# A change to a kernel

A Trainium2 kernel in Tile for eight cores. Each change is traced through the code before it is run; then its result is given, and at the end why.

## The inputs

From the reference program:

~~~python
kernel_name = 'mk_perceiver_d1_seqx_r2_fb670f'
~~~

The reference program's inputs, by name, type and shape, before any split over the cores:

~~~text
x: bfloat16 [8, 64, 512]
ctx_1024: bfloat16 [8, 1601, 512]
L0_xattn_Wq: bfloat16 [512, 512]
L0_xattn_bq: bfloat16 [512]
L0_xattn_Wk: bfloat16 [512, 512]
L0_xattn_bk: bfloat16 [512]
L0_xattn_Wv: bfloat16 [512, 512]
L0_xattn_bv: bfloat16 [512]
L0_attn_Wq: bfloat16 [512, 512]
L0_attn_Wk: bfloat16 [512, 512]
L0_attn_Wv: bfloat16 [512, 512]
L0_attn_gq: bfloat16 [32]
L0_attn_gk: bfloat16 [32]
L0_attn_Wo: bfloat16 [512, 512]
L0_attn_bo: bfloat16 [512]
L0_attn_ln_w: bfloat16 [512]
L0_attn_ln_b: bfloat16 [512]
L0_ffn_gate_w: bfloat16 [8, 512]
L0_ffn_w_gate: bfloat16 [8, 256, 512]
L0_ffn_w_up: bfloat16 [8, 256, 512]
L0_ffn_w_down: bfloat16 [8, 512, 256]
~~~

## The kernel

This version passes the check below. Parts that the changes do not touch are left out, as marked.

~~~python
import numpy as np
import ml_dtypes
import concourse.tile as tile
from concourse import mybir
BF = mybir.dt.bfloat16
F32 = mybir.dt.float32
ACT = mybir.ActivationFunctionType
ALU = mybir.AluOpType
AX = mybir.AxisListType
_ALL = ("core_a", "core_b", "hbm")
D = 512
T = 64
LN_EPS = 1e-5
SCALE = 1.0 / float(np.sqrt(512.0))
GROUPS = [list(range(8))]
W = (6, 1, 2, 1, 1, 1, 1, 1, 1, 1, 1)
LN_EXP = "natural_log_exp_and_others"
def input_shard_spec():
    return {
        "x": (_ALL, None, None),
        "ctx_1024": (_ALL, None, None),
        "L0_ffn_w_gate": (_ALL, None, None),
        "L0_ffn_w_up": (_ALL, None, None),
        "L0_ffn_w_down": (_ALL, None, None),
    }
def _consts():
    i = np.arange(128)
    ident = (i[:, None] == i[None, :]).astype(np.float32)
    swap = ((i[:, None] ^ 64) == i[None, :]).astype(np.float32)
    blk = ((i[:, None] // 32) == (i[None, :] // 32)).astype(np.float32)
    stack = ((i[:, None] % 64) == np.arange(64)[None, :]).astype(np.float32)
    rank = np.tile(np.arange(8, 0, -1, dtype=np.float32), (128, 1))
    tgt = 8.0 - (2.0 * np.arange(4)[None, :] + (i[:, None] // 64))
    return np.concatenate([ident, swap, blk, stack, rank, tgt], axis=1)
def kernel(tc: tile.TileContext, ins: dict, outs: list) -> None:
    nc = tc.nc
    PE, DVE, SC, GP, SP = nc.tensor, nc.vector, nc.scalar, nc.gpsimd, nc.sync
    mm = PE.matmul
# ... lines 39 to 45 left out
    ):
        xgu = wp.tile([128, 8, 4, D], BF, name="xgu")
        xwd = [wp.tile([128, 8, D], BF, name="xwd%d" % ic) for ic in range(2)]
        fin = sp.tile([128, 8, 256], BF, name="fin")
        ET = mybir.EngineType
# ... lines 51 to 55 left out
        ):
            wz = wp.tile([128, 512], BF, name="wz")
            GP.memset(wz[:], 0.0)
            SC.preload_act_table_set(LN_EXP)
            x_sb = wp.tile([T, D], BF, name="x_sb")
            SP.dma_start(out=x_sb[:], in_=x_d)
            cst = wp.tile([128, cst_np.shape[1]], BF, name="cst")
            SC.dma_start(out=cst[:], in_=cst_dram[:, :])
            def wload(key, name):
                t = wp.tile([128, 4, D], BF, name=name)
                SP.dma_start(out=t[:], in_=ins[key][:, :].rearrange("(c p) e -> p c e", p=128))
                return t
            wk_x = wload("L0_xattn_Wk", "wk_x")
            wq_x = wload("L0_xattn_Wq", "wq_x")
            ctxN = wp.tile([128, 12, D], BF, name="ctxN")
            ctx_v = ctx_d[0:1536, :].rearrange("(p j) d -> p j d", j=12)
            ctxL = wp.tile([34, 2, D], BF, name="ctxL")
# ... lines 73 to 76 left out
            SP.dma_start(out=ctxN[:, 8:12, :], in_=ctx_v[:, 8:12, :])
            wv_x = wload("L0_xattn_Wv", "wv_x")
            wq_a = wload("L0_attn_Wq", "wq_a")
            wk_a = wload("L0_attn_Wk", "wk_a")
            wg_n = wp.tile([128, 2, D], BF, name="wg_n")
            SP.dma_start(out=wg_n[:], in_=ins["L0_ffn_w_gate"][0].rearrange("(c p) h -> p c h", p=128))
            wu_n = wp.tile([128, 2, D], BF, name="wu_n")
            SP.dma_start(out=wu_n[:], in_=ins["L0_ffn_w_up"][0].rearrange("(c p) h -> p c h", p=128))
            wd_n = wp.tile([128, 4, 256], BF, name="wd_n")
            SP.dma_start(out=wd_n[:], in_=ins["L0_ffn_w_down"][0].rearrange("(c p) i -> p c i", p=128))
            wv_a = wload("L0_attn_Wv", "wv_a")
            wo_a = wload("L0_attn_Wo", "wo_a")
            gw_n = wp.tile([8, D], BF, name="gw_n")
            SP.dma_start(out=gw_n[:], in_=ins["L0_ffn_gate_w"][:, :])
            def row(key):
                t = wp.tile([1, D], BF, name="row_" + key)
                GP.dma_start(out=t[:], in_=ins[key][:].unsqueeze(0))
                return t
            bq = row("L0_xattn_bq")
            lnr = wp.tile([8, 128], BF, name="lnr")
            GP.dma_start(out=lnr[0:4, :], in_=ins["L0_attn_ln_b"][:].rearrange("(c p) -> c p", p=128))
            GP.dma_start(out=lnr[4:8, :], in_=ins["L0_attn_ln_w"][:].rearrange("(c p) -> c p", p=128))
            bv = row("L0_xattn_bv")
            gqk = wp.tile([32, 2], BF, name="gqk")
            GP.dma_start(out=gqk[:, 0:1], in_=ins["L0_attn_gq"][:].unsqueeze(1))
            GP.dma_start(out=gqk[:, 1:2], in_=ins["L0_attn_gk"][:].unsqueeze(1))
            bo = row("L0_attn_bo")
            ident = cst[:, 0:128]
            swap = cst[:, 128:256]
            blk = cst[:, 256:384]
# ... lines 107 to 110 left out
            def const(shape, dt, val, name, eng=DVE):
                t = wp.tile(shape, dt, name=name)
                eng.memset(t[:], val)
                return t
# ... lines 115 to 122 left out
            GP.memset(neg1[:, 0:3], -60000.0)
            lnbw = const([128, 4, 33], BF, 0.0, "lnbw", GP)
            sm = const([33, T], BF, 0.0, "sm", GP)
            def after(cur, prev):
                if prev is not None:
                    tc.add_manual_dep(
                        cur.ins,
                        prev.ins.name,
                        mybir.DependencyInfo(mybir.DependencyClass.NoSync, mybir.DependencyReason.DATA),
                        reason="order on the engine",
                    )
                return cur
            def evac(out, in_, eng):
                if eng == "v":
                    return DVE.tensor_copy(out, in_)
                return SC.copy(out, in_)
            wgu = wp.tile([128, 4, D], BF, name="wgu")
            wd = wp.tile([128, 2, D], BF, name="wd")
# ... lines 141 to 144 left out
            ):
                junk = pb.tile([128, D], F32, name="junk")
                def warm(n, cols=512):
                    for _ in range(n):
                        mm(junk[:, 0:cols], wz[:, 0:128], wz[:, 0:cols], start=True, stop=True)
                warm(W[0])
                st = sp.tile([T, 6], F32, name="ln0_st")
                mv0 = sp.tile([T, 2], F32, name="ln0_mv")
                DVE.bn_stats(out=st[:], in_=x_sb[:])
                DVE.bn_aggr(out=mv0[:], in_=st[:])
                xtp = ptr.tile([128, 4, T], BF, name="tr")
                for c in range(4):
                    PE.transpose(xtp[:, c, :], x_sb[:, c * 128 : (c + 1) * 128], id64)
                xT = sp.tile([128, 4, T], BF, name="xT")
                r0 = sp.tile([T, 1], F32, name="r0")
# ... lines 160 to 162 left out
                xn = sp.tile([T, D], BF, name="xn")
                DVE.tensor_scalar(xn[:], x_sb[:], mv0[:, 0:1], r0[:], op0=ALU.subtract, op1=ALU.mult)
                warm(W[1])
                ps = ptr.tile([128, 4, T], BF, name="tr")
                for c in range(4):
                    PE.transpose(ps[:, c, :], xn[:, c * 128 : (c + 1) * 128], id64)
                xnT = sp.tile([128, 4, T], BF, name="xnT")
                evac(xnT[:], ps[:], "v")
                wkT = wp.tile([128, 4, D], BF, name="wkT")
                for ep in range(2):
                    ps = ptr.tile([128, 2, 4, 128], BF, name="tr")
# ... lines 174 to 178 left out
                qps = pa.tile([128, 4, T], F32, name="a")
# ... lines 180 to 185 left out
                qT = sp.tile([128, 4, T], BF, name="qT")
                evac(qT[:], qps[:], "v")
                q2ps = pa.tile([128, 4, T], F32, name="a")
# ... lines 189 to 195 left out
                q2T = sp.tile([128, 4, T], BF, name="q2T")
                evac(q2T[:], q2ps[:], "v")
                NB = (512, 290)
                ctxT = [wp.tile([128, 4, 2, NB[g]], BF, name="ctxT%d" % g) for g in range(2)]
                m16 = sp.tile([128, 2], BF, name="m16")
                nm = sp.tile([128, 2], F32, name="nm")
                lsum = sp.tile([128, 2], F32, name="lsum")
                O = [sp.tile([128, D], BF, name="O%d" % g) for g in range(2)]
                swg = sp.tile([128, 2, T], BF, name="swg")
                wgt = sp.tile([128, 2], F32, name="wgt")
                P = [sp.tile([128, NB[g]], BF, name="P%d" % g) for g in range(2)]
                PT = [sp.tile([128, 4 - g, 128], BF, name="PT%d" % g) for g in range(2)]
                Ls = {}
                opss = {}
                def ctx_tr(g, jj, eng):
                    j0 = 8 * g + 2 * jj
                    ps = ptr.tile([128, 2, 4, 128], BF, name="tr")
                    for j in range(2):
                        for dc in range(4):
                            PE.transpose(ps[:, j, dc, :], ctxN[:, j0 + j, dc * 128 : (dc + 1) * 128], ident)
                    h, p0 = (jj // 2, (jj % 2) * 256) if g == 0 else (jj, 0)
                    dst = ctxT[g][:, :, h, p0 : p0 + 256].rearrange("p c (j s) -> p j c s", j=2)
                    evac(dst, ps[:], eng)
                def tail_tr(eng):
                    ps = ptr.tile([128, 2, 4, 34], BF, name="tr")
                    for h in range(2):
                        for dc in range(4):
                            PE.transpose(ps[:, h, dc, :], ctxL[:, h, dc * 128 : (dc + 1) * 128], cst[0:34, 0:34])
                    evac(ctxT[1][:, :, :, 256:290].rearrange("p c h s -> p h c s"), ps[:], eng)
                def logits(g):
                    n = NB[g]
                    L = pb.tile([128, D], F32, name="L%d" % g)
                    Ls[g] = L
                    for k in range(4):
                        for h in range(2):
                            tail = g == 1 and h == 1
                            mm(
                                L[64 * h : 64 * h + 64, 0:n],
                                q2T[:, k, :],
                                ctxT[g][:, k, h, :],
                                start=k == 0,
                                stop=k == 3 and not tail,
                            )
                            if tail and k == 3:
                                mm(L[64:128, 256:290], ones1[:], neg1[:], start=False, stop=True)
                def soft(g):
                    L = Ls[g][:, 0 : NB[g]]
                    DVE.tensor_reduce(m16[:, g : g + 1], L, axis=AX.X, op=ALU.max)
                    DVE.tensor_single_scalar(nm[:, g : g + 1], m16[:, g : g + 1], -SCALE, op=ALU.mult)
                    SC.activation(
                        P[g][:], L, ACT.Exp, bias=nm[:, g : g + 1], scale=SCALE, accum_out=lsum[:, g : g + 1]
                    )
                def ptrans(g):
                    nj, nf = 4 - g, NB[g] // 128
                    ps = ptr.tile([128, nj, 128], BF, name="tr")
                    for j in range(nf):
                        PE.transpose(ps[:, j, :], P[g][:, j * 128 : (j + 1) * 128], ident)
                    if g == 1:
                        PE.transpose(ps[0:34, 2, :], P[1][:, 256:290], ident)
                        DVE.tensor_copy(PT[1][0:34, 2, :], ps[0:34, 2, :])
                    DVE.tensor_copy(PT[g][:, 0:nf, :], ps[:, 0:nf, :])
                def pv(g, halves):
                    nj, w = 4 - g, D // halves
                    opss[g] = [
                        pb.tile([128, w], F32, name="O0p" if g == 0 else "L%d" % u) for u in range(halves)
                    ]
                    for u in range(halves):
                        for j in range(nj):
                            for h in range(2):
                                cs = slice(u * w, (u + 1) * w)
                                if g == 0:
                                    lhs, rhs = PT[0][:, j, 64 * h : 64 * h + 64], ctxN[:, 4 * h + j, cs]
                                elif j < 2:
                                    lhs, rhs = PT[1][:, j, 64 * h : 64 * h + 64], ctxN[:, 8 + 2 * h + j, cs]
                                else:
                                    lhs, rhs = PT[1][0:34, 2, 64 * h : 64 * h + 64], ctxL[:, h, cs]
                                mm(
                                    opss[g][u][64 * h : 64 * h + 64, :], lhs, rhs, start=j == 0, stop=j == nj - 1
                                )
# ... lines 275 to 279 left out
                lps = pa.tile([128, 8], BF, name="a")
                PE.transpose(lps[:], lnr[:], cst[0:8, 0:8])
                lnc = wp.tile([128, 4], F32, name="lnc")
# ... lines 283 to 287 left out
                logits(0)
                logits(1)
                soft(0)
                soft(1)
                mx = sp.tile([128, 1], BF, name="mx")
                DVE.tensor_tensor(mx[:], m16[:, 0:1], m16[:, 1:2], op=ALU.max)
                warm(W[3])
                ptrans(0)
                oth = pa.tile([128, 1], F32, name="a")
                mm(oth[:], swap, mx[:], start=True, stop=True)
                Mx = sp.tile([128, 1], F32, name="Mx")
                DVE.tensor_tensor(Mx[:], oth[:], mx[:], op=ALU.max)
                nM = sp.tile([128, 1], F32, name="nM")
                DVE.tensor_single_scalar(nM[:], Mx[:], -SCALE, op=ALU.mult)
                ptrans(1)
                ah = sp.tile([128, 2], F32, name="ah")
                SC.activation(ah[:], m16[:], ACT.Exp, bias=nM[:], scale=SCALE)
                al = sp.tile([128, 2], F32, name="al")
                DVE.tensor_tensor(al[:], ah[:], lsum[:], op=ALU.mult)
                Jf = wp.tile([128, 128], F32, name="Jf")
                GP.tensor_tensor(Jf[:], ident, swap, op=ALU.add)
                lt = pa.tile([128, 2], F32, name="a")
                pv(0, 1)
                mm(lt[:], Jf[:], al[:], start=True, stop=True)
                pv(1, 2)
                lr = sp.tile([128, 1], F32, name="lr")
                w2s = [wp.tile([128, 4, D], BF, name="w2_%d" % n) for n in range(2)]
                def scale_w(n, k, eng):
                    w = (wq_a, wk_a)[n]
                    if eng == "v":
                        DVE.tensor_scalar(w2s[n][:, k, :], w[:, k, :], lnc[:, k : k + 1], None, op0=ALU.mult)
                    else:
                        SC.activation(w2s[n][:, k, :], w[:, k, :], ACT.Copy, scale=lnc[:, k : k + 1])
                for k in range(4):
                    scale_w(0, k, "v")
# ... lines 323 to 325 left out
                for g in range(2):
                    DVE.tensor_scalar(swg[:, g, :], stack, wgt[:, g : g + 1], None, op0=ALU.mult)
                SC.copy(O[0][:], opss[0][0][:])
                evac(O[1][:, 0:256], opss[1][0][:], "v")
                evac(O[1][:, 256:512], opss[1][1][:], "s")
                bc = wp.tile([33, 2, D], BF, name="bc")
                def affine(n):
                    bp = ptr.tile([33, D], F32, name="tr")
                    for k in range(4):
                        mm(bp[:], lnbw[:, k, :], (wq_a, wk_a)[n][:, k, :], start=k == 0, stop=k == 3)
                    evac(bc[:, n, :], bp[:], "s")
                def wgu_tr(n, eng, pool):
                    w = (wg_n, wu_n)[n]
                    ps = pool.tile([128, 4, 2, 128], BF, name="tr")
                    for hc in range(4):
                        for ic in range(2):
                            PE.transpose(ps[:, hc, ic, :], w[:, ic, hc * 128 : (hc + 1) * 128], ident)
                    evac(wgu[:, :, n * 256 : (n + 1) * 256], ps[:].rearrange("p a b c -> p a (b c)"), eng)
                wgu_tr(0, "s", ptr)
                oT = sp.tile([128, 4, T], BF, name="oT")
                for u in range(2):
                    otp = ptr.tile([128, 2, T], F32, name="tr")
                    for c in range(2):
                        for g in range(2):
# ... lines 350 to 356 left out
                            )
                    evac(oT[:, 2 * u : 2 * u + 2, :], otp[:], "v")
                wgu_tr(1, "s", ptr)
                for k in range(4):
                    scale_w(1, k, "v")
                x1p = []
                for u in range(2):
                    t = pa.tile([128, 2, T], F32, name="a") if u else ptr.tile([128, 2, T], F32, name="tr")
# ... lines 365 to 373 left out
                x1b = sp.tile([128, 4, T], BF, name="x1b")
                affine(0)
                affine(1)
                evac(x1b[:, 0:2, :], x1p[0][:], "v")
                evac(x1b[:, 2:4, :], x1p[1][:], "v")
            inc_gu = cc.remote_dma_broadcast_einops(
                xgu[:], wgu[:], remote_sem=cc.sems[0], repeat="R p k f -> S p R k f"
            )
            cc.wait_inc(cc.sems[0], inc_gu, acquire=[xgu[:]])
            with (
                tc.psum_pool(name="t2", bufs=2) as ptr,
                tc.psum_pool(name="a2", bufs=2) as pa,
                tc.psum_pool(name="b2", bufs=1) as pb,
            ):
                big = pb.tile([128, 4, D], F32, name="big")
                def warm(n, cols=256):
                    for _ in range(n):
                        mm(big[:, 0, 256 : 256 + cols], wz[:, 0:128], wz[:, 0:cols], start=True, stop=True)
                x1sq = sp.tile([128, 4, T], BF, name="x1sq")
                DVE.tensor_tensor(x1sq[:], x1b[:], x1b[:], op=ALU.mult)
                mps = ptr.tile([128, T], F32, name="tr")
                eps_ = ptr.tile([128, T], F32, name="tr")
                qkp = [pa.tile([128, 2, 2, T], F32, name="a") for _ in range(2)]
                def qk_main(a):
                    for n in range(2):
                        for h in range(2):
                            sl = slice((2 * a + h) * 128, (2 * a + h + 1) * 128)
                            for k in range(4):
                                first = h == 0 and n == 0 and k == 0
                                mm(qkp[a][:, h, n, :], w2s[n][:, k, sl], x1b[:, k, :], start=first, stop=False)
                for k in range(4):
                    mm(mps[:], onesM[:], x1b[:, k, :], start=k == 0, stop=k == 3)
                qk_main(0)
                for k in range(4):
                    mm(eps_[:], onesM[:], x1sq[:, k, :], start=k == 0, stop=k == 3)
                qk_main(1)
                msq = sp.tile([128, T], F32, name="msq")
                SC.activation(msq[:], mps[:], ACT.Square)
                mean = sp.tile([128, T], F32, name="mean")
                DVE.tensor_copy(mean[:], mps[:])
                DVE.tensor_copy(sm[32:33, :], mean[32:33, :])
                var = sp.tile([128, T], F32, name="var")
                DVE.tensor_tensor(var[:], eps_[:], msq[:], op=ALU.subtract)
                DVE.tensor_single_scalar(var[:], var[:], 0.0, op=ALU.max)
                lv = sp.tile([1, T], F32, name="lv")
                SC.activation(lv[:], var[0:1, :], ACT.Ln, scale=1.0 + LN_EPS, bias=eps2[0:1, :])
                SC.activation(sm[0:1, :], lv[:], ACT.Exp, scale=0.5)
                vq = sp.tile([128, T], F32, name="vq")
                DVE.tensor_scalar(vq[:], var[:], 1.0 + LN_EPS, LN_EPS * LN_EPS, op0=ALU.mult, op1=ALU.add)
                for a in range(2):
                    for h in range(2):
                        sl = slice((2 * a + h) * 128, (2 * a + h + 1) * 128)
                        for n in range(2):
                            mm(qkp[a][:, h, n, :], bc[:, n, sl], sm[:], start=False, stop=h == 1 and n == 1)
                xc = sp.tile([128, 4, T], F32, name="xc")
                DVE.tensor_tensor(xc[:], x1b[:], mean[:].unsqueeze(1).to_broadcast([128, 4, T]), op=ALU.subtract)
                flat = [qkp[a][:].rearrange("p a b c -> p (a b c)") for a in range(2)]
                sqs = [sp.tile([128, 4 * T], BF, name="sq%d" % a) for a in range(2)]
                for a in range(2):
                    SC.activation(sqs[a][:], flat[a], ACT.Square)
                rv = sp.tile([128, T], F32, name="rv")
# ... lines 435 to 438 left out
                for a in range(2):
                    ssp = ptr.tile([128, 4 * T], F32, name="tr")
                    mm(ssp[:], blk, sqs[a][:], start=True, stop=True)
                    rn = sp.tile([128, 4 * T], F32, name="rn%d" % a)
# ... lines 443 to 453 left out
                xv = sp.tile([128, 4, T], BF, name="xv")
                DVE.tensor_tensor(xv[:], xc[:], rv[:].unsqueeze(1).to_broadcast([128, 4, T]), op=ALU.mult)
                for a in range(2):
                    qk = sp.tile([128, 2, 2, T], BF, name="qk%d" % a)
                    DVE.tensor_tensor(qk[:].rearrange("p a b c -> p (a b c)"), flat[a], rns[a][:], op=ALU.mult)
                    qks.append(qk)
                R4 = wp.tile([32, 4, 32], BF, name="R4")
                GP.tensor_copy(R4[:], cst[0:32, 0:32].unsqueeze(1).to_broadcast([32, 4, 32]))
                vps = ptr.tile([128, 256], F32, name="tr")
# ... lines 463 to 472 left out
                gkq = ptr.tile([128, D], F32, name="tr")
                gq = sp.tile([128, 4, T], F32, name="gq")
                gk = sp.tile([128, 8], F32, name="gk")
                vg = sp.tile([128, 8, 32], BF, name="vg")
                rs = sp.tile([128, 2, 4, T], BF, name="rs")
                def align(a):
                    for h in range(2):
                        for j in range(4):
                            pr = slice(32 * j, 32 * j + 32)
                            mm(
                                big[64 * h : 64 * h + 64, j, a * T : (a + 1) * T],
                                qks[a][pr, h, 1, :],
                                qks[a][pr, h, 0, :],
                                start=True,
                                stop=True,
                                tile_position=(32 * j, 64 * h),
                            )
                    ez = sp.tile([128, 4, T], F32, name="ez%d" % a)
                    SC.activation(ez[:], big[:, :, a * T : (a + 1) * T], ACT.Exp, bias=sbias[:], scale=-15.0)
                    SC.activation(ez[:], ez[:], ACT.Ln, bias=1.0)
                    return SC.activation(rs[:, a], ez[:], ACT.Exp, scale=-1.0)
                def gates(a):
                    for h in range(2):
                        mm(
                            gkq[64 * h : 64 * h + 64, 256 + 4 * a : 260 + 4 * a],
                            qks[a][:, h, 1, :],
                            GK[:],
                            start=True,
                            stop=True,
                        )
                    mm(
                        gkq[:, 128 * a : 128 * a + 128].rearrange("p (h t) -> p h t", h=2),
                        GQ[:],
                        qks[a][:, :, 0, :],
                        start=True,
                        stop=True,
                    )
                    DVE.tensor_copy(gk[:, 4 * a : 4 * a + 4], gkq[:, 256 + 4 * a : 260 + 4 * a])
                    DVE.tensor_tensor(
                        vg[:, 4 * a : 4 * a + 4, :],
                        vps[:, 128 * a : 128 * a + 128].rearrange("p (j d) -> p j d", d=32),
                        gk[:, 4 * a : 4 * a + 4].unsqueeze(2).to_broadcast([128, 4, 32]),
                        op=ALU.mult,
                    )
                    DVE.tensor_copy(
                        gq[:, 2 * a : 2 * a + 2, :],
                        gkq[:, 128 * a : 128 * a + 128].rearrange("p (h t) -> p h t", h=2),
                    )
                mm(gkq[:, 300:302], R4[:].rearrange("p a b -> p (a b)"), gqk[:], start=True, stop=True)
                gqk32 = wp.tile([128, 2], F32, name="gqk32")
                DVE.tensor_copy(gqk32[:], gkq[:, 300:302])
                GQ = wp.tile([128, 128], BF, name="GQ")
                DVE.tensor_scalar(GQ[:], blk, gqk32[:, 0:1], None, op0=ALU.mult)
                GK = wp.tile([128, 4], BF, name="GK")
                DVE.tensor_scalar(
                    GK[:], blk.rearrange("p (j d) -> p j d", j=4)[:, :, 0], gqk32[:, 1:2], None, op0=ALU.mult
                )
# ... lines 530 to 534 left out
                colT = sp.tile([128, 4, T], BF, name="colT")
                cps = [pa.tile([128, 2, T], F32, name="a") for _ in range(2)]
# ... lines 537 to 548 left out
                x2p = []
                for u in range(2):
                    t = ptr.tile([128, 2, T], F32, name="tr")
                    x2p.append(t)
                    mm(t[:], ident, x1b[:, 2 * u : 2 * u + 2, :], start=True, stop=False)
                    for m in range(2):
                        mm(t[:, m, :], bo[:, (2 * u + m) * 128 : (2 * u + m + 1) * 128], ones1[:], start=False, stop=False)
# ... lines 556 to 560 left out
                x2b = sp.tile([128, 4, T], BF, name="x2b")
                evac(x2b[:, 0:2, :], x2p[0][:], "v")
                evac(x2b[:, 2:4, :], x2p[1][:], "v")
# ... lines 564 to 567 left out
            ):
                mps = ptr.tile([128, T], F32, name="tr")
                for k in range(4):
                    mm(mps[:], onesM[:], x2b[:, k, :], start=k == 0, stop=k == 3)
                xc2 = sp.tile([128, 4, T], BF, name="xc2")
                DVE.tensor_tensor(xc2[:], x2b[:], mps[:].unsqueeze(1).to_broadcast([128, 4, T]), op=ALU.subtract)
                x2sq = sp.tile([128, 4, T], BF, name="x2sq")
                DVE.tensor_tensor(x2sq[:], x2b[:], x2b[:], op=ALU.mult)
                gwT = wp.tile([128, 4, 8], BF, name="gwT")
                ps = ptr.tile([128, 4, 8], BF, name="tr")
                for c in range(4):
                    PE.transpose(ps[:, c, :], gw_n[:, c * 128 : (c + 1) * 128], cst[0:8, 0:8])
                evac(gwT[:], ps[:], "s")
                scp = pa.tile([128, 16], F32, name="a")
                def stat_col(n, s):
                    for h in range(2):
                        for k in range(4):
                            mm(
                                scp[64 * h : 64 * h + 64, n : n + 1], s[:, k, :], onesM[:, 0:1], start=k == 0, stop=k == 3
                            )
# ... lines 588 to 592 left out
                ps = ptr.tile([128, 2, 4, 128], BF, name="tr")
                for ic in range(2):
                    for hc in range(4):
                        PE.transpose(ps[:, ic, hc, :], wd_n[:, hc, ic * 128 : (ic + 1) * 128], ident)
                evac(wd[:], ps[:].rearrange("p a b c -> p a (b c)"), "s")
                for ic in range(2):
                    inc_wd = cc.remote_dma_broadcast_einops(
                        xwd[ic][:], wd[:, ic, :], remote_sem=cc.sems[1 + ic], repeat="R p f -> S p R f"
                    )
                    cc.wait_inc(cc.sems[1 + ic], inc_wd, acquire=[xwd[ic][:]])
                gu = [pb.tile([128, D], F32, name="gu%d" % p) for p in range(4)]
                def gate_up(p):
                    for k in range(4):
                        for h in range(2):
                            mm(
                                gu[p][64 * h : 64 * h + 64, :],
                                xc2[:, k, :],
                                xgu[:, 2 * p + h, k, :],
                                start=k == 0,
                                stop=k == 3,
                            )
                mc = sp.tile([128, 2], F32, name="mc")
                DVE.tensor_copy(mc[:], scp[:, 0:2])
                msq2 = sp.tile([128, 1], F32, name="msq2")
                DVE.tensor_tensor(msq2[:], mc[:, 0:1], mc[:, 0:1], op=ALU.mult)
                v2 = sp.tile([128, 1], F32, name="v2")
# ... lines 619 to 621 left out
                r2h = sp.tile([128, 1], F32, name="r2h")
                GP.tensor_tensor(r2h[:], v2[:], mhalf[:], op=ALU.pow)
                top = sp.tile([128, 1], F32, name="top")
                DVE.tensor_reduce(top[:], scp[:, 8:16], axis=AX.X, op=ALU.max)
                eq = sp.tile([128, 8], F32, name="eq")
                DVE.scalar_tensor_tensor(eq[:], scp[:, 8:16], top[:], rankw, op0=ALU.is_ge, op1=ALU.mult)
                fst = sp.tile([128, 1], F32, name="fst")
                DVE.tensor_reduce(fst[:], eq[:], axis=AX.X, op=ALU.max)
                rw = sp.tile([128, 1], F32, name="rw")
                SC.activation(rw[:], top[:], ACT.Tanh, scale=r2h[:])
                DVE.tensor_scalar(rw[:], rw[:], 1.0, r2h[:], op0=ALU.add, op1=ALU.mult)
                rm = sp.tile([128, 4], F32, name="rm")
                DVE.tensor_scalar(rm[:], tgt, fst[:], rw[:], op0=ALU.is_equal, op1=ALU.mult)
                fp = pa.tile([128, 256], F32, name="a")
                hTs = []
                def down(p):
                    sl_ = sp.tile([128, 256], F32, name="sl%d" % p)
                    SC.activation(sl_[:], gu[p][:, 0:256], ACT.Silu, scale=rm[:, p : p + 1])
                    hh = sp.tile([128, 256], BF, name="hh%d" % p)
# ... lines 641 to 643 left out
                    ps = ptr.tile([128, 2, 128], BF, name="tr")
                    for ic in range(2):
                        PE.transpose(ps[:, ic, :], hh[:, ic * 128 : (ic + 1) * 128], ident)
                    hT = sp.tile([128, 2, 128], BF, name="hT%d" % p)
                    evac(hT[:], ps[:], "v")
                    hTs.append(hT)
                def wdown(p, ic):
                    for e in range(2):
                        for c in range(2):
                            mm(
                                fp[64 * c : 64 * c + 64, :],
                                hTs[p][:, ic, 64 * e : 64 * e + 64],
                                xwd[ic][:, 2 * p + e, 256 * c : 256 * c + 256],
                                start=False,
                                stop=p == 3 and e == 1 and ic == 1,
                            )
# ... lines 660 to 670 left out
                ob = sp.tile([128, 256], BF, name="ob")
# ... lines 672 to 674 left out
                )
                cc.wait_inc(cc.sems[3], inc_f, acquire=[fin[:]])
        for h in range(2):
            SP.dma_start(
# ... lines 679 to 682 left out
~~~

## The check

Each version is built for the chip and then run in the instruction-level simulator with its race detector on. The run must end, and the outputs must be finite and agree with the reference within bounds. A version can fail by a data race, a semaphore race, a deadlock, NaN or inf, wrong values, a read of memory that it has not written, or a refusal by the build. The simulator fills memory that was never written with NaN and refuses most reads of bytes that still belong to an earlier tile. Tile gives a tile its slot at its first write; tiles of one tag take their slots in the order in which the code first writes them, while other ready work may be reordered; a deadlock over slots is found when the kernel is built. The race detector takes semaphore waits and drains, with what follows from them, as order. Queue order serves between TensorE's matmuls and transposes, except in the row-tile case below; on another engine it does not order a compute instruction's write after an earlier compute instruction's read, whatever the distance. It also counts as data races, when nothing orders them, two engines on one PSUM bank and 32-partition quadrant, reads included; two matmuls from different row tiles of one tiling mode into one bank and quadrant; and two Pool instructions in which different Q7 cores both read or both write the same 16 partitions, the cores being counted from each operand's start partition. A wait on an engine's compute instruction covers its earlier compute instructions. Most reads of SBUF or PSUM bytes last written under another tensor's name are refused, padding included.

## Change 1, to the kernel above

~~~diff
--- before.py
+++ after.py
@@ -76,18 +76,18 @@
             SP.dma_start(out=ctxL[:, 1, :], in_=ctx_d[1567:1601, :])
             SP.dma_start(out=ctxN[:, 8:12, :], in_=ctx_v[:, 8:12, :])
             wv_x = wload("L0_xattn_Wv", "wv_x")
-            wq_a = wload("L0_attn_Wq", "wq_a")
-            wk_a = wload("L0_attn_Wk", "wk_a")
             wg_n = wp.tile([128, 2, D], BF, name="wg_n")
             SP.dma_start(out=wg_n[:], in_=ins["L0_ffn_w_gate"][0].rearrange("(c p) h -> p c h", p=128))
             wu_n = wp.tile([128, 2, D], BF, name="wu_n")
             SP.dma_start(out=wu_n[:], in_=ins["L0_ffn_w_up"][0].rearrange("(c p) h -> p c h", p=128))
+            wq_a = wload("L0_attn_Wq", "wq_a")
+            wk_a = wload("L0_attn_Wk", "wk_a")
             wd_n = wp.tile([128, 4, 256], BF, name="wd_n")
             SP.dma_start(out=wd_n[:], in_=ins["L0_ffn_w_down"][0].rearrange("(c p) i -> p c i", p=128))
+            gw_n = wp.tile([8, D], BF, name="gw_n")
+            SP.dma_start(out=gw_n[:], in_=ins["L0_ffn_gate_w"][:, :])
             wv_a = wload("L0_attn_Wv", "wv_a")
             wo_a = wload("L0_attn_Wo", "wo_a")
-            gw_n = wp.tile([8, D], BF, name="gw_n")
-            SP.dma_start(out=gw_n[:], in_=ins["L0_ffn_gate_w"][:, :])
             def row(key):
                 t = wp.tile([1, D], BF, name="row_" + key)
                 GP.dma_start(out=t[:], in_=ins[key][:].unsqueeze(0))
@@ -96,10 +96,10 @@
             lnr = wp.tile([8, 128], BF, name="lnr")
             GP.dma_start(out=lnr[0:4, :], in_=ins["L0_attn_ln_b"][:].rearrange("(c p) -> c p", p=128))
             GP.dma_start(out=lnr[4:8, :], in_=ins["L0_attn_ln_w"][:].rearrange("(c p) -> c p", p=128))
-            bv = row("L0_xattn_bv")
             gqk = wp.tile([32, 2], BF, name="gqk")
             GP.dma_start(out=gqk[:, 0:1], in_=ins["L0_attn_gq"][:].unsqueeze(1))
             GP.dma_start(out=gqk[:, 1:2], in_=ins["L0_attn_gk"][:].unsqueeze(1))
+            bv = row("L0_xattn_bv")
             bo = row("L0_attn_bo")
             ident = cst[:, 0:128]
             swap = cst[:, 128:256]
@@ -122,7 +122,6 @@
             neg1 = const([1, 34], BF, 0.0, "neg1", GP)
             GP.memset(neg1[:, 0:3], -60000.0)
             lnbw = const([128, 4, 33], BF, 0.0, "lnbw", GP)
-            sm = const([33, T], BF, 0.0, "sm", GP)
             def after(cur, prev):
                 if prev is not None:
                     tc.add_manual_dep(
@@ -285,63 +284,85 @@
                 DVE.tensor_single_scalar(lnbw[:, :, 32:33], lps[:, 4:8].unsqueeze(2), -1.0, op=ALU.mult)
                 ctx_tr(1, 0, "v")
                 ctx_tr(1, 1, "v")
+                R4 = wp.tile([32, 4, 32], BF, name="R4")
+                GP.tensor_copy(R4[:], cst[0:32, 0:32].unsqueeze(1).to_broadcast([32, 4, 32]))
+                gps = pa.tile([128, 2], F32, name="a")
+                mm(gps[:], R4[:].rearrange("p a b -> p (a b)"), gqk[:], start=True, stop=True)
+                gqk32 = wp.tile([128, 2], F32, name="gqk32")
+                DVE.tensor_copy(gqk32[:], gps[:])
+                GQ = wp.tile([128, 128], BF, name="GQ")
+                GP.tensor_scalar(GQ[:], blk, gqk32[:, 0:1], None, op0=ALU.mult)
+                GK = wp.tile([128, 4], BF, name="GK")
+                GP.tensor_scalar(
+                    GK[:], blk.rearrange("p (j d) -> p j d", j=4)[:, :, 0], gqk32[:, 1:2], None, op0=ALU.mult
+                )
                 logits(0)
                 logits(1)
+                def wgu_tr(n):
+                    w = (wg_n, wu_n)[n]
+                    ps = ptr.tile([128, 4, 2, 128], BF, name="tr")
+                    for hc in range(4):
+                        for ic in range(2):
+                            PE.transpose(ps[:, hc, ic, :], w[:, ic, hc * 128 : (hc + 1) * 128], ident)
+                    return lambda: evac(
+                        wgu[:, :, n * 256 : (n + 1) * 256], ps[:].rearrange("p a b c -> p a (b c)"), "s"
+                    )
+                w2s = [wp.tile([128, 4, D], BF, name="w2_%d" % n) for n in range(2)]
+                def scale_w(n, k):
+                    w = (wq_a, wk_a)[n]
+                    DVE.tensor_scalar(w2s[n][:, k, :], w[:, k, :], lnc[:, k : k + 1], None, op0=ALU.mult)
+                ev0 = wgu_tr(0)
+                ev1 = wgu_tr(1)
                 soft(0)
                 soft(1)
                 mx = sp.tile([128, 1], BF, name="mx")
                 DVE.tensor_tensor(mx[:], m16[:, 0:1], m16[:, 1:2], op=ALU.max)
-                warm(W[3])
                 ptrans(0)
+                ev0()
                 oth = pa.tile([128, 1], F32, name="a")
                 mm(oth[:], swap, mx[:], start=True, stop=True)
                 Mx = sp.tile([128, 1], F32, name="Mx")
                 DVE.tensor_tensor(Mx[:], oth[:], mx[:], op=ALU.max)
                 nM = sp.tile([128, 1], F32, name="nM")
                 DVE.tensor_single_scalar(nM[:], Mx[:], -SCALE, op=ALU.mult)
-                ptrans(1)
                 ah = sp.tile([128, 2], F32, name="ah")
                 SC.activation(ah[:], m16[:], ACT.Exp, bias=nM[:], scale=SCALE)
+                ev1()
                 al = sp.tile([128, 2], F32, name="al")
                 DVE.tensor_tensor(al[:], ah[:], lsum[:], op=ALU.mult)
                 Jf = wp.tile([128, 128], F32, name="Jf")
                 GP.tensor_tensor(Jf[:], ident, swap, op=ALU.add)
+                pv(0, 1)
+                ptrans(1)
                 lt = pa.tile([128, 2], F32, name="a")
-                pv(0, 1)
                 mm(lt[:], Jf[:], al[:], start=True, stop=True)
                 pv(1, 2)
+                SC.copy(O[0][:], opss[0][0][:])
+                for k in range(4):
+                    scale_w(0, k)
                 lr = sp.tile([128, 1], F32, name="lr")
-                w2s = [wp.tile([128, 4, D], BF, name="w2_%d" % n) for n in range(2)]
-                def scale_w(n, k, eng):
-                    w = (wq_a, wk_a)[n]
-                    if eng == "v":
-                        DVE.tensor_scalar(w2s[n][:, k, :], w[:, k, :], lnc[:, k : k + 1], None, op0=ALU.mult)
-                    else:
-                        SC.activation(w2s[n][:, k, :], w[:, k, :], ACT.Copy, scale=lnc[:, k : k + 1])
-                for k in range(4):
-                    scale_w(0, k, "v")
                 DVE.tensor_reduce(lr[:], lt[:], axis=AX.X, op=ALU.add)
                 DVE.reciprocal(lr[:], lr[:])
                 DVE.tensor_scalar(wgt[:], ah[:], lr[:], None, op0=ALU.mult)
                 for g in range(2):
                     DVE.tensor_scalar(swg[:, g, :], stack, wgt[:, g : g + 1], None, op0=ALU.mult)
-                SC.copy(O[0][:], opss[0][0][:])
                 evac(O[1][:, 0:256], opss[1][0][:], "v")
                 evac(O[1][:, 256:512], opss[1][1][:], "s")
-                bc = wp.tile([33, 2, D], BF, name="bc")
-                def affine(n):
-                    bp = ptr.tile([33, D], F32, name="tr")
-                    for k in range(4):
-                        mm(bp[:], lnbw[:, k, :], (wq_a, wk_a)[n][:, k, :], start=k == 0, stop=k == 3)
-                    evac(bc[:, n, :], bp[:], "s")
-                def wgu_tr(n, eng, pool):
-                    w = (wg_n, wu_n)[n]
-                    ps = pool.tile([128, 4, 2, 128], BF, name="tr")
-                    for hc in range(4):
-                        for ic in range(2):
-                            PE.transpose(ps[:, hc, ic, :], w[:, ic, hc * 128 : (hc + 1) * 128], ident)
-                    evac(wgu[:, :, n * 256 : (n + 1) * 256], ps[:].rearrange("p a b c -> p a (b c)"), eng)
-                wgu_tr(0, "s", ptr)
+                bc = wp.tile([97, D], BF, name="bc")
+                bp = ptr.tile([97, D], F32, name="tr")
+                for k in range(4):
+                    for n in range(2):
+                        mm(
+                            bp[64 * n : 64 * n + 33, :],
+                            lnbw[:, k, :],
+                            (wq_a, wk_a)[n][:, k, :],
+                            start=k == 0,
+                            stop=k == 3,
+                        )
+                for n in range(2):
+                    evac(bc[64 * n : 64 * n + 33, :], bp[64 * n : 64 * n + 33, :], "s")
+                scale_w(1, 0)
+                scale_w(1, 1)
                 oT = sp.tile([128, 4, T], BF, name="oT")
                 for u in range(2):
                     otp = ptr.tile([128, 2, T], F32, name="tr")
@@ -356,9 +377,8 @@
                                 stop=g == 1 and c == 1,
                             )
                     evac(oT[:, 2 * u : 2 * u + 2, :], otp[:], "v")
-                wgu_tr(1, "s", ptr)
-                for k in range(4):
-                    scale_w(1, k, "v")
+                scale_w(1, 2)
+                scale_w(1, 3)
                 x1p = []
                 for u in range(2):
                     t = pa.tile([128, 2, T], F32, name="a") if u else ptr.tile([128, 2, T], F32, name="tr")
@@ -372,8 +392,6 @@
                             sl = slice((2 * u + m) * 128, (2 * u + m + 1) * 128)
                             mm(x1p[u][:, m, :], wv_x[:, k, sl], oT[:, k, :], start=False, stop=k == 3 and m == 1)
                 x1b = sp.tile([128, 4, T], BF, name="x1b")
-                affine(0)
-                affine(1)
                 evac(x1b[:, 0:2, :], x1p[0][:], "v")
                 evac(x1b[:, 2:4, :], x1p[1][:], "v")
             inc_gu = cc.remote_dma_broadcast_einops(
@@ -388,9 +406,10 @@
                 big = pb.tile([128, 4, D], F32, name="big")
                 def warm(n, cols=256):
                     for _ in range(n):
-                        mm(big[:, 0, 256 : 256 + cols], wz[:, 0:128], wz[:, 0:cols], start=True, stop=True)
+                        mm(big[:, 3, 256 : 256 + cols], wz[:, 0:128], wz[:, 0:cols], start=True, stop=True)
                 x1sq = sp.tile([128, 4, T], BF, name="x1sq")
                 DVE.tensor_tensor(x1sq[:], x1b[:], x1b[:], op=ALU.mult)
+                gwp = ptr.tile([128, 4, 8], BF, name="tr")
                 mps = ptr.tile([128, T], F32, name="tr")
                 eps_ = ptr.tile([128, T], F32, name="tr")
                 qkp = [pa.tile([128, 2, 2, T], F32, name="a") for _ in range(2)]
@@ -401,30 +420,48 @@
                             for k in range(4):
                                 first = h == 0 and n == 0 and k == 0
                                 mm(qkp[a][:, h, n, :], w2s[n][:, k, sl], x1b[:, k, :], start=first, stop=False)
+                gwT = wp.tile([128, 4, 8], BF, name="gwT")
+                for c in range(4):
+                    PE.transpose(gwp[:, c, :], gw_n[:, c * 128 : (c + 1) * 128], cst[0:8, 0:8])
                 for k in range(4):
                     mm(mps[:], onesM[:], x1b[:, k, :], start=k == 0, stop=k == 3)
-                qk_main(0)
                 for k in range(4):
                     mm(eps_[:], onesM[:], x1sq[:, k, :], start=k == 0, stop=k == 3)
+                qk_main(0)
                 qk_main(1)
+                evac(gwT[:], gwp[:], "v")
                 msq = sp.tile([128, T], F32, name="msq")
                 SC.activation(msq[:], mps[:], ACT.Square)
-                mean = sp.tile([128, T], F32, name="mean")
-                DVE.tensor_copy(mean[:], mps[:])
-                DVE.tensor_copy(sm[32:33, :], mean[32:33, :])
                 var = sp.tile([128, T], F32, name="var")
                 DVE.tensor_tensor(var[:], eps_[:], msq[:], op=ALU.subtract)
                 DVE.tensor_single_scalar(var[:], var[:], 0.0, op=ALU.max)
-                lv = sp.tile([1, T], F32, name="lv")
-                SC.activation(lv[:], var[0:1, :], ACT.Ln, scale=1.0 + LN_EPS, bias=eps2[0:1, :])
-                SC.activation(sm[0:1, :], lv[:], ACT.Exp, scale=0.5)
+                mean = sp.tile([128, T], F32, name="mean")
+                DVE.tensor_copy(mean[:], mps[:])
+                sm = sp.tile([128, T], BF, name="sm")
+                DVE.tensor_copy(sm[:], mean[:])
+                lv = sp.tile([128, T], F32, name="lv")
+                SC.activation(lv[:], var[:], ACT.Ln, scale=1.0 + LN_EPS, bias=eps2[:])
+                sd = sp.tile([128, T], BF, name="sd")
+                SC.activation(sd[:], lv[:], ACT.Exp, scale=0.5)
                 vq = sp.tile([128, T], F32, name="vq")
                 DVE.tensor_scalar(vq[:], var[:], 1.0 + LN_EPS, LN_EPS * LN_EPS, op0=ALU.mult, op1=ALU.add)
-                for a in range(2):
+                def rank1(a, row0, src, last):
                     for h in range(2):
                         sl = slice((2 * a + h) * 128, (2 * a + h + 1) * 128)
                         for n in range(2):
-                            mm(qkp[a][:, h, n, :], bc[:, n, sl], sm[:], start=False, stop=h == 1 and n == 1)
+                            r = 64 * n + row0
+                            mm(
+                                qkp[a][:, h, n, :],
+                                bc[r : r + 1, sl],
+                                src[r : r + 1, :],
+                                start=False,
+                                stop=last and h == 1 and n == 1,
+                                tile_position=(r, 0),
+                            )
+                for a in range(2):
+                    rank1(a, 32, sm, False)
+                for a in range(2):
+                    rank1(a, 0, sd, True)
                 xc = sp.tile([128, 4, T], F32, name="xc")
                 DVE.tensor_tensor(xc[:], x1b[:], mean[:].unsqueeze(1).to_broadcast([128, 4, T]), op=ALU.subtract)
                 flat = [qkp[a][:].rearrange("p a b c -> p (a b c)") for a in range(2)]
@@ -453,12 +490,25 @@
                     SC.activation(rn[:], rn[:], ACT.Exp, scale=-0.5, bias=lb[:])
                 xv = sp.tile([128, 4, T], BF, name="xv")
                 DVE.tensor_tensor(xv[:], xc[:], rv[:].unsqueeze(1).to_broadcast([128, 4, T]), op=ALU.mult)
-                for a in range(2):
+                wdp = ptr.tile([128, 2, 4, 128], BF, name="tr")
+                for ic in range(2):
+                    for hc in range(4):
+                        PE.transpose(wdp[:, ic, hc, :], wd_n[:, hc, ic * 128 : (ic + 1) * 128], ident)
+                def wd_out(ic):
+                    evac(wd[:, ic, :], wdp[:, ic].rearrange("p b c -> p (b c)"), "v")
+                def norm(a):
                     qk = sp.tile([128, 2, 2, T], BF, name="qk%d" % a)
                     DVE.tensor_tensor(qk[:].rearrange("p a b c -> p (a b c)"), flat[a], rns[a][:], op=ALU.mult)
                     qks.append(qk)
-                R4 = wp.tile([32, 4, 32], BF, name="R4")
-                GP.tensor_copy(R4[:], cst[0:32, 0:32].unsqueeze(1).to_broadcast([32, 4, 32]))
+                wd_out(0)
+                norm(0)
+                wd_out(1)
+                norm(1)
+                for ic in range(2):
+                    inc_wd = cc.remote_dma_broadcast_einops(
+                        xwd[ic][:], wd[:, ic, :], remote_sem=cc.sems[1 + ic], repeat="R p f -> S p R f"
+                    )
+                    cc.wait_inc(cc.sems[1 + ic], inc_wd, acquire=[xwd[ic][:]])
                 vps = ptr.tile([128, 256], F32, name="tr")
                 wv4 = wv_a[:].rearrange("p k (a b f) -> p k b a f", a=2, b=2)
                 for k in range(4):
@@ -518,20 +568,18 @@
                         gq[:, 2 * a : 2 * a + 2, :],
                         gkq[:, 128 * a : 128 * a + 128].rearrange("p (h t) -> p h t", h=2),
                     )
-                mm(gkq[:, 300:302], R4[:].rearrange("p a b -> p (a b)"), gqk[:], start=True, stop=True)
-                gqk32 = wp.tile([128, 2], F32, name="gqk32")
-                DVE.tensor_copy(gqk32[:], gkq[:, 300:302])
-                GQ = wp.tile([128, 128], BF, name="GQ")
-                DVE.tensor_scalar(GQ[:], blk, gqk32[:, 0:1], None, op0=ALU.mult)
-                GK = wp.tile([128, 4], BF, name="GK")
-                DVE.tensor_scalar(
-                    GK[:], blk.rearrange("p (j d) -> p j d", j=4)[:, :, 0], gqk32[:, 1:2], None, op0=ALU.mult
-                )
                 align(0)
                 gates(0)
                 last_sig = align(1)
                 gates(1)
                 after(SC.preload_act_table(ACT.Silu), last_sig)
+                x2p = []
+                for u in range(2):
+                    t = big[:, u, 256:384].rearrange("p (m t) -> p m t", m=2)
+                    x2p.append(t)
+                    mm(t, ident, x1b[:, 2 * u : 2 * u + 2, :], start=True, stop=False)
+                    for m in range(2):
+                        mm(t[:, m, :], bo[:, (2 * u + m) * 128 : (2 * u + m + 1) * 128], ones1[:], start=False, stop=False)
                 colT = sp.tile([128, 4, T], BF, name="colT")
                 cps = [pa.tile([128, 2, T], F32, name="a") for _ in range(2)]
                 for a in range(2):
@@ -546,21 +594,14 @@
                                 tile_position=(64 * h, 32 * j),
                             )
                         DVE.tensor_tensor(colT[:, 2 * a + h, :], cps[h][:, a, :], gq[:, 2 * a + h, :], op=ALU.mult)
-                x2p = []
-                for u in range(2):
-                    t = ptr.tile([128, 2, T], F32, name="tr")
-                    x2p.append(t)
-                    mm(t[:], ident, x1b[:, 2 * u : 2 * u + 2, :], start=True, stop=False)
-                    for m in range(2):
-                        mm(t[:, m, :], bo[:, (2 * u + m) * 128 : (2 * u + m + 1) * 128], ones1[:], start=False, stop=False)
                 for u in range(2):
                     for k in range(4):
                         for m in range(2):
                             sl = slice((2 * u + m) * 128, (2 * u + m + 1) * 128)
                             mm(x2p[u][:, m, :], wo_a[:, k, sl], colT[:, k, :], start=False, stop=k == 3 and m == 1)
                 x2b = sp.tile([128, 4, T], BF, name="x2b")
-                evac(x2b[:, 0:2, :], x2p[0][:], "v")
-                evac(x2b[:, 2:4, :], x2p[1][:], "v")
+                evac(x2b[:, 0:2, :], x2p[0], "v")
+                evac(x2b[:, 2:4, :], x2p[1], "v")
             with (
                 tc.psum_pool(name="t3", bufs=2) as ptr,
                 tc.psum_pool(name="a3", bufs=2) as pa,
@@ -573,11 +614,6 @@
                 DVE.tensor_tensor(xc2[:], x2b[:], mps[:].unsqueeze(1).to_broadcast([128, 4, T]), op=ALU.subtract)
                 x2sq = sp.tile([128, 4, T], BF, name="x2sq")
                 DVE.tensor_tensor(x2sq[:], x2b[:], x2b[:], op=ALU.mult)
-                gwT = wp.tile([128, 4, 8], BF, name="gwT")
-                ps = ptr.tile([128, 4, 8], BF, name="tr")
-                for c in range(4):
-                    PE.transpose(ps[:, c, :], gw_n[:, c * 128 : (c + 1) * 128], cst[0:8, 0:8])
-                evac(gwT[:], ps[:], "s")
                 scp = pa.tile([128, 16], F32, name="a")
                 def stat_col(n, s):
                     for h in range(2):
@@ -590,16 +626,6 @@
                     for k in range(4):
                         mm(scp[64 * h : 64 * h + 64, 8:16], xc2[:, k, :], gwT[:, k, :], start=k == 0, stop=k == 3)
                 stat_col(1, x2sq)
-                ps = ptr.tile([128, 2, 4, 128], BF, name="tr")
-                for ic in range(2):
-                    for hc in range(4):
-                        PE.transpose(ps[:, ic, hc, :], wd_n[:, hc, ic * 128 : (ic + 1) * 128], ident)
-                evac(wd[:], ps[:].rearrange("p a b c -> p a (b c)"), "s")
-                for ic in range(2):
-                    inc_wd = cc.remote_dma_broadcast_einops(
-                        xwd[ic][:], wd[:, ic, :], remote_sem=cc.sems[1 + ic], repeat="R p f -> S p R f"
-                    )
-                    cc.wait_inc(cc.sems[1 + ic], inc_wd, acquire=[xwd[ic][:]])
                 gu = [pb.tile([128, D], F32, name="gu%d" % p) for p in range(4)]
                 def gate_up(p):
                     for k in range(4):
~~~

### Trace

1. Hunks in order.
- SP loads of `wq_a`, `wk_a`, `gw_n` move; the GP loads of `gqk` and `bv` swap.
- The GP memset of `sm` [33, T] goes.
- `R4`, `gps` (tag "a"), `gqk32`, `GQ`, `GK` move into the first phase; GQ and GK go from DVE to GP.
- `wgu_tr` now transposes into tag "tr" and returns its evacuation; two are open at once. `warm(W[3])` goes; `ptrans(1)` follows `pv(0, 1)`.
- `bc` becomes [97, D], fed by one "tr" tile `bp` [97, D].
- Second phase: `warm` moves to bank 3 of `big`; `gwp` joins tag "tr"; `sm` and `sd` become [128, T].
- The K=33 correction matmul becomes `rank1`, with K=1 and `tile_position=(r, 0)`, into `qkp[a]`.
- `wdp` (tag "tr"), `wd_out` and the two wd broadcasts on sems 1 and 2 move into the second phase.
- `x2p` moves to `big[:, u, 256:384]`. The old `gwT` and `wd` blocks leave the third phase.

2. Loads. Each tile keeps its own name. `gqk` is now read by the `gps` matmul, and both column halves are loaded by GP first. The matmul's dependence on the DMAs is tracked by Tile, so the new load order alters timing only.

3. Are GQ and GK legal on GP? `GP.tensor_scalar(GQ[:], blk, gqk32[:, 0:1], ...)` reads `blk` (SBUF, part of `cst`) and `gqk32` (SBUF), and writes SBUF. PSUM is read only by `DVE.tensor_copy(gqk32[:], gps[:])`. All operands start at partition 0, so core k serves the same 16 partitions in each. `gps` gives its "a" slot back after that copy, which needs only `gps` itself. Legal.

4. Can the deferred evacuations deadlock tag "tr"? The pool's size is in left-out lines, so take two slots as the tight case. `wgu_tr(0)` and `wgu_tr(1)` take both; `ptrans(0)` then needs the slot that `ev0()` frees, and `ev0()` is written after it. The copy in `ev0` depends on the `wgu_tr(0)` transposes alone, and nothing on ACT before it (the two Exp of `soft`) waits on `ptrans`. The copy is ready work and may run while `ptrans(0)` waits. The same holds for `ev1` and the tile of `ptrans(1)`. No cycle follows.

5. `pv(1, 2)` writes tags L0 and L1, whose former tiles are last read by `soft(0)` and `soft(1)`; both precede. `pv(0, 1)` uses `PT[0]`, which `ptrans(0)` wrote in full (nf=4). `ptrans(1)` precedes `pv(1, 2)`. Reads are covered.

6. `bp`: for k=0, n=0 writes partitions 0..32 and n=1 writes 64..96, both with start. M=33 reaches quadrants 0-1 and 2-3 respectively, so neither start clears the other's bits. K=128 uses all rows, so there are column tiles only, not row tiles; different column tiles may share the bank. The copies fill `bc` rows 0..32 and 64..96. Rows 33..63 stay unwritten; are they read? `rank1` reads rows r = 64n + 0 and 64n + 32, that is 0, 64, 32, 96. All are written.

7. The second phase's "tr" order is `gwp`, `mps`, `eps_`, with two bufs printed. `eps_` waits for `evac(gwT[:], gwp[:], "v")`, which depends on the `gwp` transposes only. No cycle. `sm` and `sd` are fully written by `DVE.tensor_copy(sm[:], mean[:])` and `SC.activation(sd[:], ...)` before use. A left-out line defines `eps2`; its full-partition shape is not printed.

8. `rank1`, run by hand. `qkp[a]` is [128, 2, 2, 64] F32: 256 × 4 = 1024 bytes per partition, inside one 2 KiB bank. `rank1(0, 32, sm, False)`:
- h=0, n=0: r=32, stationary `bc[32:33, 0:128]`, output `qkp[0][:, 0, 0, :]`, tile (32, 0).
- h=0, n=1: r=96, stationary `bc[96:97, 0:128]`, output `qkp[0][:, 0, 1, :]`, tile (96, 0).
- h=1: r=32, then r=96, into columns 128..191 and 192..255.
Each has M=128, so each writes all four quadrants. The columns are disjoint, but the bank and the quadrants are the same.

9. Question: does anything order the r=32 matmul before the r=96 one? They stand next to each other on TensorE; both operands come from `bc` and `sm`, ready before either. No wait on another engine lies between them. K=1 with start partitions 32 and 96 puts them in different row groups of the same 32-row mode. The Trainium skill, on PSUM, says that different row tiles cannot access the same PSUM bank at the same time, that the ISA does not prevent it, and that two such writes into one bank and quadrant raise a collision or give silently wrong sums. Tile leaves two TensorE instructions with queue order only, and that does not serve across row tiles. So the pair is unordered.

10. Middle and last trips: `rank1(1, 32, sm, False)` repeats it in `qkp[1]`; `rank1(0, 0, sd, True)` uses r=0 and r=64 in bank `qkp[0]`, and `rank1(1, 0, sd, True)` ends with r=64 in `qkp[1]`. Waiting for `sd` may separate the two passes, but not n=0 from n=1 inside one pass. By contrast `align` sends row tile 32j to `big[..., j, ...]`, where j picks a 512-column F32 bank, so every row tile there has a bank of its own. The replaced line used one K=33 matmul from partition 0, with no second row tile.

11. `x2p` in `big`, banks 0 and 1, columns 256..383: `align` wrote columns 0..127 with start and stop both set, so bits cleared by the later start lose no sum. ACT reads of `big` against the ident matmul are same-tensor, same-bank pairs of two engines, which Tile serializes. `warm` is now defined on bank 3, away from the open sums.

12. `wdp` is 2 × 4 × 128 × 2 = 2048 bytes, one bank, evacuated by `wd_out` on DVE before `vps` and `gkq` need both slots for long. Each broadcast follows its half of `wd` as a data dependency. `xwd` is acquired after the wait and read only in `wdown`. Sems 1 and 2 keep one use each in the printed lines.

13. Forecast: steps 2 to 7, 11 and 12 give no fault in the printed lines. Steps 8 to 10 give one that is there on every schedule: row tiles 32 and 96 (then 0 and 64) write one bank and the same quadrants back to back with only queue order between them. The race detector should stop the run at the `rank1` matmuls, before any value is compared.

Verdict before the run: it fails with a data race (chance of passing: 5 in 100).

### Result

The version failed with a data race.

~~~text
concourse.bass_interp.WorkerRaceCondition: Worker process crashed during simulation: 1 (exit code 1), 2 (exit code 1), 3 (exit code 1), 4 (exit code 1), 5 (exit code 1), 6 (exit code 1), 7 (exit code 1), 8 (exit code 1)
Worker 1 raised bass_rust.PsumBankConflict: PSUM bank conflict (core 0): PE WRITE(a_569) and the earlier PE WRITE(a_569) both use PSUM bank 2, partitions 0-31, and nothing orders them: the earlier instruction is PE instruction #543 and engine PE is only synchronized with PE instructions through #477. PSUM collision: two Tensor Engine matmuls from different row tiles (stationary operands at SBUF partitions 32 and 96, tiling mode 32x128) write the same PSUM bank quadrant (partitions 0-127 and 0-127) without ordering. The PE array runs different row tiles of one tiling mode concurrently; on trn2  [cut]
Prior Instruction I-632 :  PE Matmult wait:S[DVE_88]>=58 out=[dt.float32@a_569_set:[[256, 128], [1, 64]]] in=[dt.bfloat16@sm_624_set+2048:[[64, 1], [1, 64]], dt.bfloat16@bc_493_set+16384:[[512, 1], [1, 128]]] start_tensor_calc=False stop_tensor_calc=False tile_size=(32, 128) tile_position=(32, 0) ldweights=False  layer=timed_kernel
Current Instruction I-633 :  PE Matmult out=[dt.float32@a_569_set+64:[[256, 128], [1, 64]]] in=[dt.bfloat16@sm_624_set+6144:[[64, 1], [1, 64]], dt.bfloat16@bc_493_set+49152:[[512, 1], [1, 128]]] start_tensor_calc=False stop_tensor_calc=False tile_size=(32, 128) tile_position=(96, 0) ldweights=False  layer=timed_kernel
Prior Instruction Traceback:
File "kernel.py", line 462, in kernel
rank1(a, 32, sm, False)
File "kernel.py", line 453, in rank1
mm(
~~~

## Trying a fix

Steps 8 to 10 found this fault: I-632 is the first `rank1` matmul, tile (32, 0), and I-633 the second, tile (96, 0), both into `a_569`, bank 2. All corrections to one bank need one row tile, so the four `bc` rows go to partition 0.

~~~diff
--- before.py
+++ after.py
@@ -349,5 +349,5 @@
                 evac(O[1][:, 0:256], opss[1][0][:], "v")
                 evac(O[1][:, 256:512], opss[1][1][:], "s")
-                bc = wp.tile([97, D], BF, name="bc")
+                bc = wp.tile([1, 2, 2, D], BF, name="bc")
                 bp = ptr.tile([97, D], F32, name="tr")
                 for k in range(4):
@@ -361,5 +361,7 @@
                         )
                 for n in range(2):
-                    evac(bc[64 * n : 64 * n + 33, :], bp[64 * n : 64 * n + 33, :], "s")
+                    for i in range(2):
+                        r = 64 * n + 32 * i
+                        evac(bc[0:1, n, i, :], bp[r : r + 1, :], "s")
                 scale_w(1, 0)
                 scale_w(1, 1)
@@ -446,19 +448,17 @@
                 vq = sp.tile([128, T], F32, name="vq")
                 DVE.tensor_scalar(vq[:], var[:], 1.0 + LN_EPS, LN_EPS * LN_EPS, op0=ALU.mult, op1=ALU.add)
-                def rank1(a, row0, src, last):
+                def rank1(a, i, src, last):
                     for h in range(2):
                         sl = slice((2 * a + h) * 128, (2 * a + h + 1) * 128)
                         for n in range(2):
-                            r = 64 * n + row0
                             mm(
                                 qkp[a][:, h, n, :],
-                                bc[r : r + 1, sl],
-                                src[r : r + 1, :],
+                                bc[0:1, n, i, sl],
+                                src[0:1, :],
                                 start=False,
                                 stop=last and h == 1 and n == 1,
-                                tile_position=(r, 0),
                             )
                 for a in range(2):
-                    rank1(a, 32, sm, False)
+                    rank1(a, 1, sm, False)
                 for a in range(2):
                     rank1(a, 0, sd, True)
~~~

Every `rank1` matmul now has K=1 from partition 0, so queue order serves for both the mean and deviation passes. The products stay the same. `bc` grows from 1024 to 4096 bytes per partition, and four copies move rows 0, 32, 64 and 96 to partition 0, which ScalarE should accept. The main risk is a later fault in the moved `x2p` or broadcast lines that this early stop hid. Chance of passing: 82 in 100.

The patched version passed the check.

The run confirms one row tile for all `rank1` matmuls, and that ScalarE's four copies to partition 0 are accepted; it was not made on a chip. The patch cures the fault and keeps the split. It costs two more copies and 3072 more bytes per partition, and no `rank1` matmul keeps a row tile other than 0. "need one row tile" is too strong: a wait between row tiles, or a bank each, would also serve.

## Why change 1 failed

The rule is in the Trainium skill's PSUM page and in the message: different row tiles of one mode must not access one bank and quadrant at the same time, and software must order them. Before the change, one K=33 matmul per output, from partition 0, left a single row tile. A chip would be harmed: the page reports error 1004 from four fp32 columns per matmul up, and these write 64.

The trace in hindsight. Steps 8 to 10 decided it and hold on the pairs inside a pass. Step 10 is loose on the two passes: a wait for `sd` covers ScalarE, not the earlier matmuls, so r=32 in the first pass and r=0 in the second, both into `qkp[0]`, are unordered as well. Step 4's "The same holds" passes over the order: `ev1()` is written before `ptrans(1)`, not after it. Step 12's "before `vps` and `gkq` need both slots for long" names no order: with bufs=2, `gkq` cannot get a slot while `wdp` and `vps` hold both, and the two `wd_out` copies that free the slot of `wdp` need nothing that is written after them, so no cycle follows.

Step 4 took two slots as a guess, its pool being left out, and step 7 left the shape of `eps2` open. The patched version keeps the deferred evacuations, the moved `wdp` and the full-height `eps2[:]` read, so the pass settles these for the simulator. On a chip: not run.

To carry over. When one matmul is split into several with `tile_position`, list the row start and the PSUM bank and quadrants of each pair, across passes too: different row tiles of one mode in one bank and quadrant need an order beyond the TensorE queue, a bank each as in `align`, or operands moved to one row tile as in the patch.
